# A change to a kernel

A Trainium2 kernel in raw Bass. Each change is traced through the code before it is run; then its result is given, and at the end why.

## The inputs

From the reference program:

~~~python
kernel_name = 'mk_dlrm_tower_d1_rec_r8_9929d6'
~~~

The reference program's inputs, by name, type and shape:

~~~text
dense_ctx: float32 [1024, 16]
ids: int32 [1024, 32]
tbl_0: float32 [12500, 32]
tbl_1: float32 [1250, 32]
tbl_2: float32 [125000, 32]
tbl_3: float32 [12500, 32]
tbl_4: float32 [12500, 32]
tbl_5: float32 [12500, 32]
tbl_6: float32 [1000, 32]
tbl_7: float32 [125000, 32]
tbl_8: float32 [125000, 32]
tbl_9: float32 [12500, 32]
tbl_10: float32 [1000, 32]
tbl_11: float32 [1000, 32]
tbl_12: float32 [1000, 32]
tbl_13: float32 [1000, 32]
tbl_14: float32 [1000, 32]
tbl_15: float32 [1250, 32]
tbl_16: float32 [125000, 32]
tbl_17: float32 [1250, 32]
tbl_18: float32 [1000, 32]
tbl_19: float32 [125000, 32]
tbl_20: float32 [125000, 32]
tbl_21: float32 [125000, 32]
tbl_22: float32 [1000, 32]
tbl_23: float32 [1250, 32]
tbl_24: float32 [1250, 32]
tbl_25: float32 [12500, 32]
tbl_26: float32 [1250, 32]
tbl_27: float32 [1250, 32]
tbl_28: float32 [1000, 32]
tbl_29: float32 [1000, 32]
tbl_30: float32 [1000, 32]
tbl_31: float32 [1250, 32]
W_top1: float32 [145, 512]
b_top1: float32 [512]
W_top2: float32 [512, 256]
b_top2: float32 [256]
W_top3: float32 [256, 1]
L0_rec_W0: float32 [128, 1024]
L0_rec_b0: float32 [128]
L0_rec_W1: float32 [128, 2048]
L0_rec_b1: float32 [128]
L0_rec_W2: float32 [1, 2048]
L0_rec_b2: float32 [1]
~~~

## The kernel

This version passes the check below.

~~~python
from contextlib import ExitStack
import concourse.bass as bass
from concourse import mybir
F32 = mybir.dt.float32
F32R = mybir.dt.float32r
I32 = mybir.dt.int32
ALU = mybir.AluOpType
ACT = mybir.ActivationFunctionType
AX_X = mybir.AxisListType.X
P = 128
BANK = 512
BATCH, FIELDS, DIM = 1024, 32, 32
HID = 64
CHUNK = 1024
ROWS = CHUNK // DIM
CHUNKS = BATCH * DIM // CHUNK
QUADS = P // FIELDS
PART = CHUNK // QUADS
GATHERS = PART // DIM
ROLLS = 4
H_ROLL = 16
UNROLL = 4
PAIR = 2
PAIRS0 = ROLLS // PAIR
PAIRS1 = ROLLS
RING = 3
SPLIT_RING = 2
DENSE = 16
TOP1, TOP2 = 512, 256
M1, M2 = TOP1 // P, TOP2 // P
def x_shift(quad, b):
    return ROLLS * quad + b
def first0(c):
    return (c - 1) * (PAIRS0 + PAIRS1) + PAIRS0 if not isinstance(c, int) or c > 0 else 0
def first1(c):
    return c * (PAIRS0 + PAIRS1) + PAIRS0 + (0 if is_last(c) else PAIRS0)
def slot0(c):
    return first0(c) % RING if isinstance(c, int) else first0(1) % RING
def slot1(c):
    return first1(c) % RING if isinstance(c, int) else first1(1) % RING
def is_last(c):
    return isinstance(c, int) and c == CHUNKS - 1
def not_first(c, n=1):
    return not isinstance(c, int) or c >= n
assert (PAIRS0 + PAIRS1) % RING == 0 and PAIRS1 % SPLIT_RING == 0
def build_tower(nc, gather_ids, row_base, table, w0, w0_swapped, w1_whole, w1_split, w2, b0, b1, b2,
                dense_t, wt1a, wt1b, bt1, wt2, bt2, wt3, out):
    with ExitStack() as ctx:
        def sb(name, shape, dt=F32):
            return ctx.enter_context(nc.sbuf_tensor(name, shape, dt))
        def psum(name, cols):
            return ctx.enter_context(nc.psum_tensor(name, [P, cols], F32))
        def sem(name):
            return ctx.enter_context(nc.semaphore(name))
        x_dram = nc.dram_tensor("x_dram", [CHUNKS, 2, FIELDS, CHUNK], F32).ap()
        w0_sb = sb("w0_sb", [P, ROLLS + QUADS, P])
        w1_sb = sb("w1_sb", [P, PAIRS1 * PAIR, P])
        w1_hi = sb("w1_hi", [P, PAIRS1 * PAIR, P], F32R)
        w1_lo = sb("w1_lo", [P, PAIRS1 * PAIR, P], F32R)
        w2_sb = sb("w2_sb", [P, QUADS, HID])
        b0_sb = sb("b0_sb", [P, 1])
        b1_sb = sb("b1_sb", [P, 1])
        b2_sb = sb("b2_sb", [P, 1])
        half_ones = sb("half_ones", [P, FIELDS])
        wt1a_sb = sb("wt1a_sb", [P, TOP1])
        wt1b_sb = sb("wt1b_sb", [1 + DENSE, TOP1])
        wt2_sb = sb("wt2_sb", [P, M1, TOP2])
        wt3_sb = sb("wt3_sb", [P, M2])
        bt1_sb = sb("bt1_sb", [P, M1])
        bt2_sb = sb("bt2_sb", [P, M2])
        ids_sb = sb("ids_sb", [P, CHUNKS * GATHERS], I32)
        base_sb = sb("base_sb", [P, UNROLL * GATHERS], I32)
        rows_sb = sb("rows_sb", [P, UNROLL * GATHERS], I32)
        gathered = sb("gathered", [P, UNROLL, PART])
        x_part = sb("x_part", [P, 2, PART])
        x_part16 = sb("x_part16", [P, 2, PART])
        x_base = sb("x_base", [P, 2, CHUNK])
        x_roll = sb("x_roll", [P, 2, ROLLS, CHUNK])
        h_roll = sb("h_roll", [P, 2, ROLLS, CHUNK])
        pairs16 = sb("pairs16", [P, 2, PART])
        prod = sb("prod", [P, RING, PAIR, CHUNK])
        raw = sb("raw", [P, PAIR, CHUNK])
        prod_hi = sb("prod_hi", [P, SPLIT_RING, PAIR, CHUNK], F32R)
        prod_lo = sb("prod_lo", [P, SPLIT_RING, PAIR, CHUNK], F32R)
        direct = sb("direct", [P, 2, CHUNK])
        h2 = sb("h2", [P, 2, BANK])
        h2v = sb("h2v", [P, UNROLL, BANK])
        z2_sb = sb("z2_sb", [P, BANK])
        z2_sum = sb("z2_sum", [P, CHUNKS // UNROLL * (BANK // DIM)])
        top_a = sb("top_a", [P, BATCH])
        top_b = sb("top_b", [1 + DENSE, BATCH])
        w0_swap = h2v[:, 0:2, :].rearrange("p a (t n) -> p (a t) n", n=P)
        w1_raw = h2v[:, 2:4, :].rearrange("p a (t n) -> p (a t) n", n=P)
        mlp1 = h_roll[:, 0, :, :]
        mlp2 = x_roll[:, 0, 0:M2, :]
        y_sb = direct[0:1, 0, :]
        z0_ps = psum("z0_ps", CHUNK)
        z1_ps = psum("z1_ps", CHUNK)
        v_ps = psum("v_ps", BANK)
        z2_ps = psum("z2_ps", BANK)
        mlp_ps = psum("mlp_ps", 2 * BANK)
        ids_loaded = sem("ids_loaded")
        rows_made = sem("rows_made")
        gather_done = [sem(f"gather_done{u}") for u in range(UNROLL)]
        x_stored = [sem(f"x_stored{s}") for s in range(2)]
        x_base_loaded = [sem(f"x_base_loaded{s}") for s in range(2)]
        x_roll_loaded = [[sem(f"x_roll_loaded{s}_{b}") for b in range(ROLLS)] for s in range(2)]
        w0_loaded = sem("w0_loaded")
        w1_loaded = sem("w1_loaded")
        biases_loaded = sem("biases_loaded")
        mlp_loaded = sem("mlp_loaded")
        w0_ready = sem("w0_ready")
        w1_hi_ready = sem("w1_hi_ready")
        w1_ready = sem("w1_ready")
        ones_zeroed = sem("ones_zeroed")
        ones_ready = sem("ones_ready")
        pairs16_ready = sem("pairs16_ready")
        prod_ready = sem("prod_ready")
        prod_used = sem("prod_used")
        raw_ready = sem("raw_ready")
        hi_ready = sem("hi_ready")
        lo_ready = sem("lo_ready")
        split_used = sem("split_used")
        v_done = sem("v_done")
        z2_done = sem("z2_done")
        h1_ready = sem("h1_ready")
        h1_rolled = [sem(f"h1_rolled{s}") for s in range(2)]
        direct0_ready = sem("direct0_ready")
        direct1_ready = sem("direct1_ready")
        h2_ready = sem("h2_ready")
        h2v_ready = sem("h2v_ready")
        direct_summed = sem("direct_summed")
        z2_relu = sem("z2_relu")
        z2_summed = sem("z2_summed")
        z2_row = sem("z2_row")
        mlp_done = sem("mlp_done")
        mlp_relu = sem("mlp_relu")
        y_ready = sem("y_ready")
        y_stored = sem("y_stored")
        def wait(eng, s, value):
            if not isinstance(value, int) or value > 0:
                eng.wait_ge(s, value)
        def settled(eng, value):
            return value if isinstance(value, int) else eng.snap(eng.to_reg(value))
        def over_chunks(eng, step):
            groups = CHUNKS // UNROLL
            for u in range(UNROLL):
                step(u, u, 0)
            with eng.Fori(1, groups - 1) as group:
                for u in range(UNROLL):
                    step(group * UNROLL + u, u, group)
            for u in range(UNROLL):
                step((groups - 1) * UNROLL + u, u, groups - 1)
        block = ctx.enter_context(nc.Block())
        @block.gpsimd
        def _(pool):
            pool.dma_start(ids_sb[:, :], gather_ids).then_inc(ids_loaded, 16)
            pool.dma_start(base_sb[:, :], row_base).then_inc(ids_loaded, 16)
            nc.gpsimd.memset(half_ones[:, :], 0.0).then_inc(ones_zeroed, 1)
            pool.wait_ge(ones_zeroed, 1)
            nc.gpsimd.memset(half_ones[0:HID, 0:1], 1.0).then_inc(ones_ready, 1)
            nc.gpsimd.memset(half_ones[HID:P, 1:2], 1.0).then_inc(ones_ready, 1)
            pool.wait_ge(ids_loaded, 32)
            pool.wait_ge(ones_ready, 2)
            def gather_group(group):
                cols = UNROLL * GATHERS
                made = settled(pool, group + 1)
                for u in range(UNROLL):
                    wait(pool, gather_done[u], 16 * GATHERS * group)
                    if not isinstance(group, int):
                        pool.wait_ge(x_stored[u % 2], 16 * (group * UNROLL + u - UNROLL - u % 2 + 2))
                nc.gpsimd.tensor_tensor(rows_sb[:, :], ids_sb[:, bass.ds(group * cols, cols)], base_sb[:, :],
                                        ALU.add).then_inc(rows_made, 1)
                pool.wait_ge(ids_loaded, 32)
                pool.wait_ge(rows_made, made)
                for u in range(UNROLL):
                    for g in range(GATHERS):
                        col = u * GATHERS + g
                        nc.gpsimd.indirect_dma_start(
                            gathered[:, u, g * DIM:(g + 1) * DIM], None, table,
                            bass.IndirectOffsetOnAxis(ap=rows_sb[:, col:col + 1], axis=0),
                        ).then_inc(gather_done[u], 16)
            gather_group(0)
            with pool.Fori(1, CHUNKS // UNROLL) as group:
                gather_group(group)
        @block.sync
        def _(sp):
            def store_x(c, u):
                at = c * (2 * FIELDS * CHUNK)
                sp.wait_ge(gather_done[u], 16 * GATHERS * ((c - u) // UNROLL + 1) if isinstance(c, int)
                           else (c - u) * (16 * GATHERS // UNROLL) + 16 * GATHERS)
                for copy in range(2):
                    to = bass.AP(x_dram.tensor, at + copy * (FIELDS * CHUNK),
                                 [[PART, QUADS], [CHUNK, FIELDS], [1, PART]])
                    sp.dma_start(to, gathered[:, u, :]).then_inc(x_stored[u % 2], 16)
            def load_x(c, u):
                s = u % 2
                at = c * (2 * FIELDS * CHUNK)
                reuses = not_first(c, 2)
                stored = settled(sp, 16 * (c - s + 2))
                if reuses:
                    before = settled(sp, c - 1)
                    products0_before = settled(sp, first0(c - 2) + PAIRS0)
                    products1_before = [settled(sp, first1(c - 2) + b + 1) for b in range(ROLLS)]
                sp.wait_ge(x_stored[s], stored)
                if reuses:
                    sp.wait_ge(v_done, before)
                    sp.wait_ge(pairs16_ready, before)
                    sp.wait_ge(prod_ready, products0_before)
                sp.dma_start(x_base[:, s, :], bass.AP(x_dram.tensor, at, [[0, QUADS], [CHUNK, FIELDS], [1, CHUNK]])
                             ).then_inc(x_base_loaded[s], 16)
                sp.dma_start(x_part[:, s, :], bass.AP(x_dram.tensor, at,
                                                      [[PART, QUADS], [CHUNK, FIELDS], [1, PART]])
                             ).then_inc(x_base_loaded[s], 16)
                sp.dma_start(x_part16[:, s, :], bass.AP(x_dram.tensor, at + FIELDS // 2 * CHUNK,
                                                        [[PART, QUADS], [CHUNK, FIELDS], [1, PART]])
                             ).then_inc(x_base_loaded[s], 16)
                for b in range(ROLLS):
                    if reuses:
                        sp.wait_ge(prod_ready, products1_before[b])
                    src = bass.AP(x_dram.tensor, at + x_shift(0, b) * CHUNK,
                                  [[x_shift(1, 0) * CHUNK, QUADS], [CHUNK, FIELDS], [1, CHUNK]])
                    sp.dma_start(x_roll[:, s, b, :], src).then_inc(x_roll_loaded[s][b], 16)
            store_x(0, 0)
            def step(c, u, group):
                if not is_last(c):
                    store_x(c + 1, (u + 1) % UNROLL)
                load_x(c, u)
            over_chunks(sp, step)
        @block.vector
        def _(dve):
            dve.wait_ge(w0_loaded, 32)
            nc.vector.tensor_tensor(w0_sb[:, :, :], w0_sb[:, :, :], w0_swap[:, :, :], ALU.add).then_inc(w0_ready, 1)
            def twice(ap):
                return ap.unsqueeze(1).to_broadcast([P, PAIR, CHUNK])
            def whole(n, slot, in0, in1):
                wait(dve, prod_used, n - RING + 1)
                nc.vector.tensor_tensor(prod[:, slot % RING, :, :], in0, in1, ALU.mult).then_inc(prod_ready, 1)
            def products0(c, u):
                s = u % 2
                dve.wait_ge(x_base_loaded[s], (c - s + 2) * 24)
                if not_first(c, 2):
                    dve.wait_ge(prod_used, first0(c - 2) + PAIRS0)
                nc.vector.tensor_tensor(pairs16[:, s, :], x_part[:, s, :], x_part16[:, s, :], ALU.mult
                                        ).then_inc(pairs16_ready, 1)
                for k in range(PAIRS0):
                    for b in range(k * PAIR, (k + 1) * PAIR):
                        dve.wait_ge(x_roll_loaded[s][b], (c - s + 2) * 8)
                    whole(first0(c) + k, slot0(c) + k, twice(x_base[:, s, :]), x_roll[:, s, k * PAIR:(k + 1) * PAIR, :])
            def split_product(c, s, b):
                wait(dve, lo_ready, c * PAIRS1 + b)
                nc.vector.tensor_tensor(raw[:, :, :], h_roll[:, s, PAIR:2 * PAIR, :], twice(x_roll[:, s, b, :]), ALU.mult
                                        ).then_inc(raw_ready, 1)
            def split_rest(c, b):
                dve.wait_ge(hi_ready, c * PAIRS1 + b + 1)
                nc.vector.tensor_tensor(prod_lo[:, b % SPLIT_RING, :, :], raw[:, :, :], prod_hi[:, b % SPLIT_RING, :, :],
                                        ALU.subtract).then_inc(lo_ready, 1)
            def layer2(c, u, group):
                dve.wait_ge(v_done, c + 1)
                dve.wait_ge(h2_ready, 2 * (c + 1))
                wait(dve, z2_done, group)
                nc.vector.tensor_tensor(h2v[:, u, :], v_ps[:, :], h2[:, u % 2, :], ALU.mult).then_inc(h2v_ready, 1)
            def sum_direct(c, u):
                dve.wait_ge(direct0_ready, c + 1)
                dve.wait_ge(direct1_ready, c + 1)
                nc.vector.tensor_reduce(top_a[:, bass.ds(c * ROWS, ROWS)],
                                        direct[:, u % 2, :].rearrange("p (r d) -> p r d", d=DIM),
                                        AX_X, ALU.add).then_inc(direct_summed, 1)
            def sum_z2(group):
                dve.wait_ge(z2_relu, group + 1)
                cols = BANK // DIM
                nc.vector.tensor_reduce(z2_sum[:, bass.ds(group * cols, cols)],
                                        z2_sb[:, :].rearrange("p (r d) -> p r d", d=DIM),
                                        AX_X, ALU.add).then_inc(z2_summed, 1)
            def step(c, u, group):
                s = u % 2
                if not is_last(c):
                    products0(c + 1, (u + 1) % UNROLL)
                dve.wait_ge(h1_ready, 2 * (c + 1))
                dve.wait_ge(h1_rolled[s], (c - s + 2) * (16 * (ROLLS - 1)))
                for b in range(ROLLS):
                    split_product(c, s, b)
                    whole(first1(c) + b, slot1(c) + b, h_roll[:, s, 0:PAIR, :], twice(x_roll[:, s, b, :]))
                    if b == 1 and not_first(c):
                        layer2(c - 1, (u - 1) % UNROLL, group if u else group - 1)
                        sum_direct(c - 1, (u - 1) % UNROLL)
                    if b == 2 and u == 1 and not_first(c, UNROLL):
                        sum_z2(group - 1)
                    split_rest(c, b)
            products0(0, 0)
            dve.wait_ge(w1_loaded, 48)
            nc.vector.tensor_copy(w1_hi[:, :, :], w1_raw).then_inc(w1_hi_ready, 1)
            dve.wait_ge(w1_hi_ready, 1)
            nc.vector.tensor_tensor(w1_lo[:, :, :], w1_raw, w1_hi[:, :, :], ALU.subtract).then_inc(w1_ready, 1)
            over_chunks(dve, step)
            layer2(CHUNKS - 1, UNROLL - 1, CHUNKS // UNROLL - 1)
            sum_direct(CHUNKS - 1, UNROLL - 1)
            sum_z2(CHUNKS // UNROLL - 1)
        @block.tensor
        def _(pe):
            def mm(*args, **kw):
                return nc.tensor.matmul(*args, **kw)
            def over_banks(ps, weights, tile, start=False, stop=False):
                for j in range(CHUNK // BANK):
                    cols = slice(j * BANK, (j + 1) * BANK)
                    last = mm(ps[:, cols], weights, tile[:, cols], start=start, stop=stop)
                return last
            def whole(ps, n, slot, weights, start=False, stop=False):
                pe.wait_ge(prod_ready, n + 1)
                over_banks(ps, weights[:, 0, :], prod[:, slot % RING, 0, :], start=start)
                return over_banks(ps, weights[:, 1, :], prod[:, slot % RING, 1, :], stop=stop).then_inc(prod_used, 1)
            def split(ps, c, b, stop=False):
                pe.wait_ge(lo_ready, c * PAIRS1 + b + 1)
                slot = b % SPLIT_RING
                for k in range(PAIR):
                    t = b * PAIR + k
                    over_banks(ps, w1_hi[:, t, :], prod_hi[:, slot, k, :])
                    over_banks(ps, w1_hi[:, t, :], prod_lo[:, slot, k, :])
                    last = over_banks(ps, w1_lo[:, t, :], prod_hi[:, slot, k, :], stop=stop and k == PAIR - 1)
                return last.then_inc(split_used, 1)
            def layer0(c, u):
                s = u % 2
                wait(pe, h1_ready, 2 * c)
                wait(pe, direct0_ready, c)
                whole(z0_ps, first0(c), slot0(c), w0_sb[:, 0:PAIR, :], start=True)
                pe.wait_ge(pairs16_ready, c + 1)
                for q in range(QUADS):
                    mm(z0_ps[:, q * PART:(q + 1) * PART], w0_sb[:, ROLLS + q, :], pairs16[:, s, :],
                       start=False, stop=False)
                for k in range(1, PAIRS0):
                    whole(z0_ps, first0(c) + k, slot0(c) + k, w0_sb[:, k * PAIR:(k + 1) * PAIR, :],
                          stop=k == PAIRS0 - 1)
            def layer2_v(c, u):
                wait(pe, h2v_ready, c)
                for q in range(QUADS):
                    half, at = divmod(q * PART, BANK)
                    last = mm(v_ps[half * HID:(half + 1) * HID, at:at + PART], w2_sb[:, q, :],
                              x_part[:, u % 2, :], start=True, stop=True)
                last.then_inc(v_done, 1)
            def layer2_sum(h2v_count, z2_relu_count):
                pe.wait_ge(h2v_ready, h2v_count)
                wait(pe, z2_relu, z2_relu_count)
                for u in range(UNROLL):
                    last = mm(z2_ps[FIELDS * u:FIELDS * (u + 1), :], half_ones[:, :], h2v[:, u, :],
                              start=True, stop=True)
                last.then_inc(z2_done, 1)
            def step(c, u, group):
                if not is_last(c):
                    layer0(c + 1, (u + 1) % UNROLL)
                wait(pe, h2_ready, 2 * c)
                wait(pe, direct1_ready, c)
                for b in range(ROLLS):
                    whole(z1_ps, first1(c) + b, slot1(c) + b, w1_sb[:, b * PAIR:(b + 1) * PAIR, :], start=b == 0)
                    split(z1_ps, c, b, stop=b == ROLLS - 1)
                    if b == 1:
                        layer2_v(c, u)
                    if b == 2 and u == 0 and not_first(c):
                        layer2_sum(c, group - 1)
            pe.wait_ge(w0_ready, 1)
            layer0(0, 0)
            pe.wait_ge(w1_ready, 1)
            pe.wait_ge(ones_ready, 2)
            over_chunks(pe, step)
            layer2_sum(CHUNKS, CHUNKS // UNROLL - 1)
            pe.wait_ge(mlp_loaded, 16 * 7)
            pe.wait_ge(direct_summed, CHUNKS)
            pe.wait_ge(z2_row, 16 * 2 * UNROLL)
            n = 0
            halves = BATCH // BANK
            for j in range(halves):
                for m in range(M1):
                    wait(pe, mlp_relu, n - 1)
                    to = mlp_ps[:, n % 2 * BANK:(n % 2 + 1) * BANK]
                    cols = slice(j * BANK, (j + 1) * BANK)
                    mm(to, wt1a_sb[:, m * P:(m + 1) * P], top_a[:, cols], start=True, stop=False)
                    mm(to, wt1b_sb[:, m * P:(m + 1) * P], top_b[:, cols], start=False, stop=True
                       ).then_inc(mlp_done, 1)
                    n += 1
            for j in range(halves):
                pe.wait_ge(mlp_relu, (j + 1) * M1)
                for m in range(M2):
                    wait(pe, mlp_relu, n - 1)
                    for k in range(M1):
                        last = mm(mlp_ps[:, n % 2 * BANK:(n % 2 + 1) * BANK], wt2_sb[:, k, m * P:(m + 1) * P],
                                  mlp1[:, k, j * BANK:(j + 1) * BANK], start=k == 0, stop=k == M1 - 1)
                    last.then_inc(mlp_done, 1)
                    n += 1
            for j in range(halves):
                pe.wait_ge(mlp_relu, halves * M1 + (j + 1) * M2)
                wait(pe, mlp_relu, n - 1)
                for k in range(M2):
                    last = mm(mlp_ps[0:1, n % 2 * BANK:(n % 2 + 1) * BANK], wt3_sb[:, k:k + 1],
                              mlp2[:, k, j * BANK:(j + 1) * BANK], start=k == 0, stop=k == M2 - 1)
                last.then_inc(mlp_done, 1)
                n += 1
        @block.scalar
        def _(act):
            act.dma_start(w0_sb[:, :, :], w0).then_inc(w0_loaded, 16)
            act.dma_start(w0_swap[:, :, :], w0_swapped).then_inc(w0_loaded, 16)
            act.dma_start(b0_sb[:, :], b0).then_inc(biases_loaded, 16)
            act.dma_start(b1_sb[:, :], b1).then_inc(biases_loaded, 16)
            act.dma_start(b2_sb[:, :], b2).then_inc(biases_loaded, 16)
            act.dma_start(w1_raw, w1_split).then_inc(w1_loaded, 16)
            act.dma_start(w1_sb[:, :, :], w1_whole).then_inc(w1_loaded, 16)
            act.dma_start(w2_sb[:, :, :], w2).then_inc(w1_loaded, 16)
            act.dma_start(wt1a_sb[:, :], wt1a).then_inc(mlp_loaded, 16)
            act.dma_start(wt1b_sb[:, :], wt1b).then_inc(mlp_loaded, 16)
            act.dma_start(wt2_sb[:, :, :], wt2).then_inc(mlp_loaded, 16)
            act.dma_start(wt3_sb[:, :], wt3).then_inc(mlp_loaded, 16)
            act.dma_start(bt1_sb[:, :], bt1).then_inc(mlp_loaded, 16)
            act.dma_start(bt2_sb[:, :], bt2).then_inc(mlp_loaded, 16)
            act.dma_start(top_b[1:1 + DENSE, :], dense_t).then_inc(mlp_loaded, 16)
            def relu0(c, u):
                s = u % 2
                act.wait_ge(prod_used, first0(c) + PAIRS0)
                if not_first(c, 2):
                    act.wait_ge(prod_ready, first1(c - 2) + PAIRS1)
                for half in range(2):
                    nc.scalar.activation(h_roll[half * HID:(half + 1) * HID, s, 0, :], z0_ps[0:HID, :], ACT.Relu,
                                         bias=b0_sb[0:HID, :]).then_inc(h1_ready, 1)
                wait(act, direct_summed, c - 1)
                nc.scalar.activation(direct[0:HID, s, :], z0_ps[HID:P, :], ACT.Relu,
                                     bias=b0_sb[HID:P, :]).then_inc(direct0_ready, 1)
                act.wait_ge(h1_ready, 2 * (c + 1))
                for a in range(1, ROLLS):
                    r = H_ROLL * a
                    act.dma_start(h_roll[0:P - r, s, a, :], h_roll[r:P, s, 0, :]).then_inc(h1_rolled[s], 16)
                    act.dma_start(h_roll[P - r:P, s, a, :], h_roll[0:r, s, 0, :]).then_inc(h1_rolled[s], 16)
            def relu1(c, u):
                s = u % 2
                act.wait_ge(split_used, (c + 1) * PAIRS1)
                wait(act, h2v_ready, c - 1)
                for half in range(2):
                    nc.scalar.activation(h2[half * HID:(half + 1) * HID, s, :],
                                         z1_ps[0:HID, half * BANK:(half + 1) * BANK], ACT.Relu,
                                         bias=b1_sb[0:HID, :]).then_inc(h2_ready, 1)
                nc.scalar.activation(direct[HID:P, s, :], z1_ps[HID:P, :], ACT.Relu,
                                     bias=b1_sb[HID:P, :]).then_inc(direct1_ready, 1)
            def relu2(done, summed):
                act.wait_ge(z2_done, done)
                wait(act, z2_summed, summed)
                nc.scalar.activation(z2_sb[:, :], z2_ps[:, :], ACT.Relu, bias=b2_sb[:, :]).then_inc(z2_relu, 1)
            def round_products(c, b):
                act.wait_ge(raw_ready, c * PAIRS1 + b + 1)
                wait(act, split_used, c * PAIRS1 + b + 1 - SPLIT_RING)
                nc.scalar.copy(prod_hi[:, b % SPLIT_RING, :, :], raw[:, :, :]).then_inc(hi_ready, 1)
            def step(c, u, group):
                round_products(c, 0)
                if not_first(c):
                    relu1(c - 1, (u - 1) % UNROLL)
                round_products(c, 1)
                if not is_last(c):
                    relu0(c + 1, (u + 1) % UNROLL)
                round_products(c, 2)
                round_products(c, 3)
                if u == 0 and not_first(c):
                    relu2(group, group - 1)
            act.wait_ge(biases_loaded, 48)
            relu0(0, 0)
            over_chunks(act, step)
            relu1(CHUNKS - 1, UNROLL - 1)
            relu2(CHUNKS // UNROLL, CHUNKS // UNROLL - 1)
            act.wait_ge(z2_summed, CHUNKS // UNROLL)
            row = top_b[0:1, :].rearrange("p (g u h r) -> p u h g r", u=UNROLL, h=2, r=BANK // DIM)
            for u in range(UNROLL):
                for half in range(2):
                    p = FIELDS * u + half
                    act.dma_start(row[:, u, half, :, :],
                                  z2_sum[p:p + 1, :].rearrange("p (g r) -> p g r", r=BANK // DIM)
                                  ).then_inc(z2_row, 16)
            act.wait_ge(mlp_loaded, 16 * 7)
            act.wait_ge(prod_ready, first1(CHUNKS - 1) + PAIRS1)
            n = 0
            halves = BATCH // BANK
            for j in range(halves):
                for m in range(M1):
                    act.wait_ge(mlp_done, n + 1)
                    nc.scalar.activation(mlp1[:, m, j * BANK:(j + 1) * BANK],
                                         mlp_ps[:, n % 2 * BANK:(n % 2 + 1) * BANK], ACT.Relu,
                                         bias=bt1_sb[:, m:m + 1]).then_inc(mlp_relu, 1)
                    n += 1
            for j in range(halves):
                for m in range(M2):
                    act.wait_ge(mlp_done, n + 1)
                    nc.scalar.activation(mlp2[:, m, j * BANK:(j + 1) * BANK],
                                         mlp_ps[:, n % 2 * BANK:(n % 2 + 1) * BANK], ACT.Relu,
                                         bias=bt2_sb[:, m:m + 1]).then_inc(mlp_relu, 1)
                    n += 1
            for j in range(halves):
                act.wait_ge(mlp_done, n + 1)
                nc.scalar.copy(y_sb[:, j * BANK:(j + 1) * BANK],
                               mlp_ps[0:1, n % 2 * BANK:(n % 2 + 1) * BANK]).then_inc(y_ready, 1)
                n += 1
            act.wait_ge(y_ready, halves)
            act.dma_start(out.rearrange("b o -> o b"), y_sb[:, :]).then_inc(y_stored, 16)
            act.wait_ge(y_stored, 16)
def lay_out(inputs):
    import numpy as np
    a = {k: np.asarray(v) for k, v in inputs.items()}
    tables = [a[f"tbl_{f}"] for f in range(FIELDS)]
    first_row = np.cumsum([0] + [t.shape[0] for t in tables[:-1]]).astype(np.int32)
    r = np.arange(P)
    quad, i = r // FIELDS, r % FIELDS
    arrays = {"table": np.concatenate(tables, axis=0)}
    arrays["gather_ids"] = a["ids"].reshape(CHUNKS, QUADS, GATHERS, FIELDS).transpose(1, 3, 0, 2).reshape(P, -1)
    arrays["row_base"] = np.repeat(first_row[i][:, None], UNROLL * GATHERS, axis=1)
    w0 = a["L0_rec_W0"].reshape(P, FIELDS, FIELDS)
    w0_tiles = np.zeros((P, ROLLS + QUADS, P), w0.dtype)
    w0_swapped = np.zeros_like(w0_tiles)
    for b in range(ROLLS):
        j = (i + x_shift(quad, b)) % FIELDS
        w0_tiles[:, b, :] = w0[:, i, j].T
        keep = r[i != j]
        w0_swapped[keep, b, :] = w0[:, j[keep], i[keep]].T
    low = np.arange(FIELDS // 2)
    for q in range(QUADS):
        w0_tiles[q * FIELDS + low, ROLLS + q, :] = w0[:, low, low + FIELDS // 2].T
        w0_swapped[q * FIELDS + low, ROLLS + q, :] = w0[:, low + FIELDS // 2, low].T
    arrays["w0"], arrays["w0_swapped"] = w0_tiles, w0_swapped
    w1 = a["L0_rec_W1"].reshape(P, HID, FIELDS)
    for name, copies in (("w1_whole", range(0, PAIR)), ("w1_split", range(PAIR, ROLLS))):
        arrays[name] = np.stack([w1[:, (r + H_ROLL * k) % HID, (i + x_shift(quad, b)) % FIELDS].T
                                 for b in range(ROLLS) for k in copies], axis=1)
    w2 = a["L0_rec_W2"].reshape(HID, FIELDS)
    w2_tiles = np.zeros((P, QUADS, HID), w2.dtype)
    for q in range(QUADS):
        w2_tiles[q * FIELDS:(q + 1) * FIELDS, q, :] = w2.T
    arrays["w2"] = w2_tiles
    arrays["b0"], arrays["b1"] = a["L0_rec_b0"][:, None], a["L0_rec_b1"][:, None]
    arrays["b2"] = np.repeat(a["L0_rec_b2"][:, None], P, axis=0)
    arrays["dense_t"] = a["dense_ctx"].T
    arrays["wt1a"], arrays["wt1b"] = a["W_top1"][:P], a["W_top1"][P:]
    arrays["bt1"] = a["b_top1"].reshape(M1, P).T
    arrays["wt2"] = a["W_top2"].reshape(M1, P, TOP2).transpose(1, 0, 2)
    arrays["bt2"] = a["b_top2"].reshape(M2, P).T
    arrays["wt3"] = a["W_top3"].reshape(M2, P).T
    return {k: np.ascontiguousarray(v) for k, v in arrays.items()}
_ORDER = ["gather_ids", "row_base", "table", "w0", "w0_swapped", "w1_whole", "w1_split", "w2", "b0", "b1", "b2",
          "dense_t", "wt1a", "wt1b", "bt1", "wt2", "bt2", "wt3"]
def kernel(**inputs):
    import numpy as _np
    import concourse.bacc as _bacc
    from concourse import mybir as _mybir
    from concourse.bass_utils import run_bass_kernel_spmd as _run
    nc = _bacc.Bacc("TRN2", target_bir_lowering=False, num_devices=1)
    laid = lay_out(inputs)
    arrays, args = {}, []
    for name in _ORDER:
        arrays[f"in_{name}"] = laid[name]
        args.append(nc.dram_tensor(f"in_{name}", laid[name].shape, _mybir.dt.from_np(laid[name].dtype),
                                   kind="ExternalInput").ap())
    out = nc.dram_tensor("out_y", (BATCH, 1), _mybir.dt.from_np(_np.dtype("float32")), kind="ExternalOutput").ap()
    build_tower(nc, *args, out)
    r = _run(nc, [arrays], core_ids=[0])
    return r.results[0]["out_y"]
~~~

## The check

Each version is built for the chip and then run in the instruction-level simulator with its race detector on. The run must end, and the outputs must be finite and agree with the reference within bounds. A version can fail by a data race, a semaphore race, a deadlock, NaN or inf, wrong values, a read of memory that it has not written, or a refusal by the build. The simulator fills memory that was never written with NaN and refuses most reads of bytes that still belong to an earlier tile.

## Change 1, to the kernel above

~~~diff
--- before.py
+++ after.py
@@ -63,7 +63,7 @@
         b2_sb = sb("b2_sb", [P, 1])
         half_ones = sb("half_ones", [P, FIELDS])
         wt1a_sb = sb("wt1a_sb", [P, TOP1])
-        wt1b_sb = sb("wt1b_sb", [1 + DENSE, TOP1])
+        wt1b_sb = sb("wt1b_sb", [P, TOP1])
         wt2_sb = sb("wt2_sb", [P, M1, TOP2])
         wt3_sb = sb("wt3_sb", [P, M2])
         bt1_sb = sb("bt1_sb", [P, M1])
@@ -88,7 +88,7 @@
         z2_sb = sb("z2_sb", [P, BANK])
         z2_sum = sb("z2_sum", [P, CHUNKS // UNROLL * (BANK // DIM)])
         top_a = sb("top_a", [P, BATCH])
-        top_b = sb("top_b", [1 + DENSE, BATCH])
+        top_b = sb("top_b", [P, BATCH])
         w0_swap = h2v[:, 0:2, :].rearrange("p a (t n) -> p (a t) n", n=P)
         w1_raw = h2v[:, 2:4, :].rearrange("p a (t n) -> p (a t) n", n=P)
         mlp1 = h_roll[:, 0, :, :]
@@ -99,6 +99,7 @@
         v_ps = psum("v_ps", BANK)
         z2_ps = psum("z2_ps", BANK)
         mlp_ps = psum("mlp_ps", 2 * BANK)
+        mlp_banks = [t[:, k * BANK:(k + 1) * BANK] for t in (z0_ps, z1_ps, mlp_ps) for k in range(2)]
         ids_loaded = sem("ids_loaded")
         rows_made = sem("rows_made")
         gather_done = [sem(f"gather_done{u}") for u in range(UNROLL)]
@@ -114,6 +115,7 @@
         w1_ready = sem("w1_ready")
         ones_zeroed = sem("ones_zeroed")
         ones_ready = sem("ones_ready")
+        top_b_zeroed = sem("top_b_zeroed")
         pairs16_ready = sem("pairs16_ready")
         prod_ready = sem("prod_ready")
         prod_used = sem("prod_used")
@@ -151,15 +153,22 @@
                     step(group * UNROLL + u, u, group)
             for u in range(UNROLL):
                 step((groups - 1) * UNROLL + u, u, groups - 1)
+        def rows_of_z2(eng, half):
+            eng.wait_ge(z2_summed, CHUNKS // UNROLL)
+            row = top_b[0:1, :].rearrange("p (g u h r) -> p u h g r", u=UNROLL, h=2, r=BANK // DIM)
+            for u in range(UNROLL):
+                p = FIELDS * u + half
+                eng.dma_start(row[:, u, half, :, :], z2_sum[p:p + 1, :].rearrange("p (g r) -> p g r", r=BANK // DIM)
+                              ).then_inc(z2_row, 16)
         block = ctx.enter_context(nc.Block())
         @block.gpsimd
         def _(pool):
-            pool.dma_start(ids_sb[:, :], gather_ids).then_inc(ids_loaded, 16)
-            pool.dma_start(base_sb[:, :], row_base).then_inc(ids_loaded, 16)
             nc.gpsimd.memset(half_ones[:, :], 0.0).then_inc(ones_zeroed, 1)
             pool.wait_ge(ones_zeroed, 1)
             nc.gpsimd.memset(half_ones[0:HID, 0:1], 1.0).then_inc(ones_ready, 1)
             nc.gpsimd.memset(half_ones[HID:P, 1:2], 1.0).then_inc(ones_ready, 1)
+            nc.gpsimd.memset(top_b[:, :], 0.0).then_inc(top_b_zeroed, 1)
+            pool.wait_ge(top_b_zeroed, 1)
             pool.wait_ge(ids_loaded, 32)
             pool.wait_ge(ones_ready, 2)
             def gather_group(group):
@@ -221,12 +230,14 @@
                     src = bass.AP(x_dram.tensor, at + x_shift(0, b) * CHUNK,
                                   [[x_shift(1, 0) * CHUNK, QUADS], [CHUNK, FIELDS], [1, CHUNK]])
                     sp.dma_start(x_roll[:, s, b, :], src).then_inc(x_roll_loaded[s][b], 16)
-            store_x(0, 0)
             def step(c, u, group):
-                if not is_last(c):
-                    store_x(c + 1, (u + 1) % UNROLL)
+                store_x(c, u)
                 load_x(c, u)
+            sp.dma_start(ids_sb[:, :], gather_ids).then_inc(ids_loaded, 16)
+            sp.dma_start(base_sb[:, :], row_base).then_inc(ids_loaded, 16)
             over_chunks(sp, step)
+            sp.wait_ge(top_b_zeroed, 1)
+            rows_of_z2(sp, 1)
         @block.vector
         def _(dve):
             dve.wait_ge(w0_loaded, 32)
@@ -362,34 +373,44 @@
             pe.wait_ge(ones_ready, 2)
             over_chunks(pe, step)
             layer2_sum(CHUNKS, CHUNKS // UNROLL - 1)
+            halves = BATCH // BANK
+            banks = len(mlp_banks)
+            def free_bank(n):
+                wait(pe, mlp_relu, n - banks + 1)
+                return mlp_banks[n % banks]
+            def top1_a(n):
+                j, m = divmod(n, M1)
+                mm(free_bank(n), wt1a_sb[:, m * P:(m + 1) * P], top_a[:, j * BANK:(j + 1) * BANK],
+                   start=True, stop=False)
+            def top1_b(n):
+                j, m = divmod(n, M1)
+                mm(mlp_banks[n % banks], wt1b_sb[:, m * P:(m + 1) * P], top_b[:, j * BANK:(j + 1) * BANK],
+                   start=False, stop=True).then_inc(mlp_done, 1)
             pe.wait_ge(mlp_loaded, 16 * 7)
             pe.wait_ge(direct_summed, CHUNKS)
+            pe.wait_ge(h2_ready, 2 * CHUNKS)
+            for n in range(banks):
+                top1_a(n)
             pe.wait_ge(z2_row, 16 * 2 * UNROLL)
-            n = 0
-            halves = BATCH // BANK
-            for j in range(halves):
-                for m in range(M1):
-                    wait(pe, mlp_relu, n - 1)
-                    to = mlp_ps[:, n % 2 * BANK:(n % 2 + 1) * BANK]
-                    cols = slice(j * BANK, (j + 1) * BANK)
-                    mm(to, wt1a_sb[:, m * P:(m + 1) * P], top_a[:, cols], start=True, stop=False)
-                    mm(to, wt1b_sb[:, m * P:(m + 1) * P], top_b[:, cols], start=False, stop=True
-                       ).then_inc(mlp_done, 1)
-                    n += 1
+            for n in range(halves * M1):
+                if n >= banks:
+                    top1_a(n)
+                top1_b(n)
+            n = halves * M1
             for j in range(halves):
                 pe.wait_ge(mlp_relu, (j + 1) * M1)
                 for m in range(M2):
-                    wait(pe, mlp_relu, n - 1)
+                    to = free_bank(n)
                     for k in range(M1):
-                        last = mm(mlp_ps[:, n % 2 * BANK:(n % 2 + 1) * BANK], wt2_sb[:, k, m * P:(m + 1) * P],
+                        last = mm(to, wt2_sb[:, k, m * P:(m + 1) * P],
                                   mlp1[:, k, j * BANK:(j + 1) * BANK], start=k == 0, stop=k == M1 - 1)
                     last.then_inc(mlp_done, 1)
                     n += 1
             for j in range(halves):
                 pe.wait_ge(mlp_relu, halves * M1 + (j + 1) * M2)
-                wait(pe, mlp_relu, n - 1)
+                to = free_bank(n)
                 for k in range(M2):
-                    last = mm(mlp_ps[0:1, n % 2 * BANK:(n % 2 + 1) * BANK], wt3_sb[:, k:k + 1],
+                    last = mm(to[0:1, :], wt3_sb[:, k:k + 1],
                               mlp2[:, k, j * BANK:(j + 1) * BANK], start=k == 0, stop=k == M2 - 1)
                 last.then_inc(mlp_done, 1)
                 n += 1
@@ -409,6 +430,7 @@
             act.dma_start(wt3_sb[:, :], wt3).then_inc(mlp_loaded, 16)
             act.dma_start(bt1_sb[:, :], bt1).then_inc(mlp_loaded, 16)
             act.dma_start(bt2_sb[:, :], bt2).then_inc(mlp_loaded, 16)
+            act.wait_ge(top_b_zeroed, 1)
             act.dma_start(top_b[1:1 + DENSE, :], dense_t).then_inc(mlp_loaded, 16)
             def relu0(c, u):
                 s = u % 2
@@ -460,14 +482,7 @@
             over_chunks(act, step)
             relu1(CHUNKS - 1, UNROLL - 1)
             relu2(CHUNKS // UNROLL, CHUNKS // UNROLL - 1)
-            act.wait_ge(z2_summed, CHUNKS // UNROLL)
-            row = top_b[0:1, :].rearrange("p (g u h r) -> p u h g r", u=UNROLL, h=2, r=BANK // DIM)
-            for u in range(UNROLL):
-                for half in range(2):
-                    p = FIELDS * u + half
-                    act.dma_start(row[:, u, half, :, :],
-                                  z2_sum[p:p + 1, :].rearrange("p (g r) -> p g r", r=BANK // DIM)
-                                  ).then_inc(z2_row, 16)
+            rows_of_z2(act, 0)
             act.wait_ge(mlp_loaded, 16 * 7)
             act.wait_ge(prod_ready, first1(CHUNKS - 1) + PAIRS1)
             n = 0
@@ -476,20 +491,20 @@
                 for m in range(M1):
                     act.wait_ge(mlp_done, n + 1)
                     nc.scalar.activation(mlp1[:, m, j * BANK:(j + 1) * BANK],
-                                         mlp_ps[:, n % 2 * BANK:(n % 2 + 1) * BANK], ACT.Relu,
+                                         mlp_banks[n % len(mlp_banks)], ACT.Relu,
                                          bias=bt1_sb[:, m:m + 1]).then_inc(mlp_relu, 1)
                     n += 1
             for j in range(halves):
                 for m in range(M2):
                     act.wait_ge(mlp_done, n + 1)
                     nc.scalar.activation(mlp2[:, m, j * BANK:(j + 1) * BANK],
-                                         mlp_ps[:, n % 2 * BANK:(n % 2 + 1) * BANK], ACT.Relu,
+                                         mlp_banks[n % len(mlp_banks)], ACT.Relu,
                                          bias=bt2_sb[:, m:m + 1]).then_inc(mlp_relu, 1)
                     n += 1
             for j in range(halves):
                 act.wait_ge(mlp_done, n + 1)
                 nc.scalar.copy(y_sb[:, j * BANK:(j + 1) * BANK],
-                               mlp_ps[0:1, n % 2 * BANK:(n % 2 + 1) * BANK]).then_inc(y_ready, 1)
+                               mlp_banks[n % len(mlp_banks)][0:1, :]).then_inc(y_ready, 1)
                 n += 1
             act.wait_ge(y_ready, halves)
             act.dma_start(out.rearrange("b o -> o b"), y_sb[:, :]).then_inc(y_stored, 16)
@@ -529,7 +544,8 @@
     arrays["b0"], arrays["b1"] = a["L0_rec_b0"][:, None], a["L0_rec_b1"][:, None]
     arrays["b2"] = np.repeat(a["L0_rec_b2"][:, None], P, axis=0)
     arrays["dense_t"] = a["dense_ctx"].T
-    arrays["wt1a"], arrays["wt1b"] = a["W_top1"][:P], a["W_top1"][P:]
+    arrays["wt1a"] = a["W_top1"][:P]
+    arrays["wt1b"] = np.pad(a["W_top1"][P:], ((0, P - 1 - DENSE), (0, 0)))
     arrays["bt1"] = a["b_top1"].reshape(M1, P).T
     arrays["wt2"] = a["W_top2"].reshape(M1, P, TOP2).transpose(1, 0, 2)
     arrays["bt2"] = a["b_top2"].reshape(M2, P).T
~~~

### Trace

**Step 1. Hunks.**
- `wt1b_sb` and `top_b` grow from 17 to 128 partitions.
- `mlp_banks`: six PSUM banks, two each from `z0_ps`, `z1_ps`, `mlp_ps`.
- New semaphore `top_b_zeroed`.
- New helper `rows_of_z2(eng, half)`: waits `z2_summed >= 8`, then four DMAs from `z2_sum` into `top_b[0:1]`, each adding 16 to `z2_row`.
- Pool: the `ids_sb` and `base_sb` DMAs leave; a memset of `top_b` and a wait on it arrive.
- SP: `store_x(c, u)` comes directly before `load_x(c, u)`; SP issues the id DMAs and ends with `rows_of_z2(sp, 1)`.
- PE: the MLP rotates over six banks; new wait `h2_ready >= 64`; six `top1_a` are issued early.
- ACT: waits `top_b_zeroed` before the `dense_t` DMA; calls `rows_of_z2(act, 0)`; reads `mlp_banks[n % 6]`.
- Host: `wt1b` is padded by 111 zero rows.

**Step 2. Shapes and space.** Do the wider tiles cost space? A row of `top_b` stays 4096 bytes and a row of `wt1b_sb` 2048 bytes; the allocator reserves a row on all 128 partitions either way, so nothing grows. `W_top1[P:]` filled a `[17, 512]` tile before, and 17 + 111 = 128 matches the new tile. `top1_b` contracts over 128 partitions on both operands and writes 512 fp32 columns, one bank. PSUM tensors are unchanged at 2+2+1+1+2 = 8 banks, and each `mlp_banks` slice starts at a multiple of 512 columns.

**Step 3. Writers of `top_b`.** Rows 17 to 127 come only from the memset, row 0 from eight DMAs, rows 1 to 16 from `dense_t`. Does the memset precede each DMA? ACT has `act.wait_ge(top_b_zeroed, 1)` before `dense_t`, and its row DMAs come later in the same stream, behind that wait. SP has `sp.wait_ge(top_b_zeroed, 1)`. PE reads after `mlp_loaded >= 112`, the full count of seven DMAs including `dense_t`, itself behind the memset. `z2_row` gets 4×16 from each engine, and PE waits for all 128. Half 0 and half 1 address disjoint columns through `h` and read partitions 0, 32, 64, 96 and 1, 33, 65, 97 after `z2_summed >= 8`. Zero rows times zero weights add nothing. The semaphore has one increment, so value 1 has one meaning.

**Step 4. Startup.** SP issues the id DMAs before any wait; Pool still waits `ids_loaded >= 32`, the full count. The memset depends on `ones_zeroed` only, so ACT's new wait always clears, and `w0`, biases and `w1` are issued ahead of it. The memset's Pool neighbours write `half_ones`, other bytes. No cycle forms.

**Step 5. SP order and `x_stored`.** Store c adds 32 to `x_stored[c % 2]`. `load_x` waits `16 * (c - s + 2)`: c=0 gives 32, c=1 gives 32, c=2 gives 64, c=31 gives 512, the total of 16 odd stores. Can store c+2 fill the count for store c? It is issued after load c has waited, so no. `store_x` waits `gather_done[u]`: 128 for c=0; in the loop `(c-u)*32 + 128`, 256 for group 1; 1024 for c=28. The new arguments keep `c - u = 4*group`.

**Step 6. Pool's wait on `x_stored`.** For group g it waits `16 * (4g + u - 4 - u%2 + 2)`: at g=1, 32, 32, 64, 64; the larger values are the full count of stores 0 to 3. Can the intermediate 32 be met by mixed increments? Store 2 is issued after load 0 waited for 32, so 32 means store 0 alone; the same holds for stores 1 and 3. Can store 4 overshoot 64? It needs `gather_done[0] >= 256`, which follows these waits. Deadlock? Group 1 needs store 3, which follows load 2, which waits `v_done >= 1`, `pairs16_ready >= 1` and `prod_ready` of chunk 0 up to `first1(0) + 4 = 8`. Those need chunks 0 and 1 only, already loaded. At g=7 the stores 24 to 27 depend likewise on chunks up to 25. The change lengthens the path without closing a loop.

**Step 7. Reusing `z0_ps`.** `top1_a(0)` and `(1)` overwrite it; its last readers are the three activations of `relu0(31)`. The last increments `direct0_ready`; `sum_direct(31)` waits `direct0_ready >= 32` and lifts `direct_summed` to 32, which PE awaits. The other two raise `h1_ready` to 64; DVE waits for it in step 31 before products that PE consumes through `prod_ready`. All three reads are therefore complete.

**Step 8. Reusing `z1_ps`.** `top1_a(2)` and `(3)` overwrite it. `relu1(31)` reads it in two activations on `h2_ready` (total 64) and one on `direct1_ready`. `pe.wait_ge(h2_ready, 2 * CHUNKS)` covers the first two, `direct_summed >= 32` the third. The remaining PSUM read, `relu2`, is on `z2_ps`, a bank outside the rotation. `top_a` is whole at `direct_summed >= 32`, `wt1a_sb` at `mlp_loaded`.

**Step 9. Six open groups.** Does one `start=True` spoil another group? The Trainium skill, "PSUM — Partial Sum Buffer", states that a first matmul clears the written-bits only in the bank holding its output. n=0 to 5 use six banks, and each `top1_b(n)` accumulates on bits set by its `top1_a(n)`. No other matmul into that bank lies between. `free_bank` asks for n−5 ≤ 0 here and emits no wait.

**Step 10. Rotation by hand.**
- n=6, bank 0: waits `mlp_relu >= 1`, the relu of n=0. n=7, bank 1: `>= 2`.
- Layer 2, n=8, 9 (banks 2, 3): `>= 4`, then 3 and 4; relus of n=2, 3 are done, and `mlp1` half 0 comes from n=0 to 3.
- n=10, 11 (banks 4, 5): `>= 8` covers `mlp1` half 1 and both banks.
- Layer 3, n=12 (bank 0): `>= 10`, covering `mlp2` half 0 (n=8, 9) and the reader n=6. n=13 (bank 1): `>= 12`, the total of 12 increments, covering reader n=7.

ACT waits `mlp_done >= n + 1`; increments come once per n in order, and the Trainium skill, "TensorE: Matmul & The Clock Gate", states that matmuls complete in program order. ACT and PE index by the same `n % 6`. While ACT reads bank n%6, PE writes only other banks until the relu's increment. The copy at n=12 reads bank 0 while n=13 writes bank 1.

**Step 11. Aliases and the end.** `mlp1` and `mlp2` alias `h_roll` and `x_roll`. ACT keeps `prod_ready >= 192` (`first1(31)` = 186 + 2, plus 4). The last `split_product` precedes through `lo_ready`, awaited by PE before any `mlp_done`. `x_part` and `direct` are not touched anew; `y_sb` is written after `direct_summed`. The removed ACT block carried the `z2_summed` wait, which the helper keeps. SP's last DMAs land before PE passes `z2_row >= 128`, so before the output is stored.

**Step 12. Forecast.** No fault was found. The riskiest new access is the early `top1_a(2)` and `(3)` write into `z1_ps` against the reads of `relu1(31)`; `pe.wait_ge(h2_ready, 2 * CHUNKS)` with `pe.wait_ge(direct_summed, CHUNKS)` closes it. Next is the `top_b` memset, closed by the `top_b_zeroed` waits. The version is expected to pass.

Verdict before the run: it passes the check (chance of passing: 88 in 100).

### Result

The version failed with a data race.

~~~text
RaceCondition: Serialization hazard (Pool instruction with Q7 core 0 writing SBUF partitions 64-79 then Pool instruction with Q7 core 4 writing SBUF partitions 64-79): the earlier instruction is Pool instruction #7 and engine Pool is only synchronized with Pool instructions through #5 when the current instruction issues; two Q7 cores both reading, or both writing, the same 16 SBUF partitions at the same time can corrupt data and hang the Pool engine (seen on trn2 hardware). Make the Pool engine wait for the earlier instruction's completion before it issues the current one.
Earlier instruction:
I-55 :  PL Memset out=[dt.float32@half_ones_set+2049:[[32, 64], [1, 1]]] mode=Const constant=1065353216  update:S[ones_ready]++1
Current instruction:
I-56 :  PL Memset out=[dt.float32@top_b_set:[[1024, 128], [1, 1024]]] mode=Const constant=0  update:S[top_b_zeroed]++1
~~~

## Trying a fix

Pool instruction #7, the earlier one, is I-55, the memset of `half_ones[HID:P, 1:2]`; +2049 is 64*32+1. The Q7 cores are counted from its start partition 64, so core 0 writes partitions 64-79. The current I-56, the added `top_b` memset, starts at partition 0, so core 4 writes 64-79. Nothing waits between them: Pool is synchronized only through #5, likely the zeroing memset awaited through `ones_zeroed`. Step 4 compared bytes, but this hazard needs only shared partitions. The change put the memset before `pool.wait_ge(ones_ready, 2)`. Both `ones_ready` increments must be awaited before `top_b` is set. Moving that existing wait does this without a new semaphore. The later `tensor_tensor` already follows the `top_b_zeroed` wait; no other printed Pool pair needs mending.

~~~diff
--- before.py
+++ after.py
@@ -168,8 +168,8 @@
             nc.gpsimd.memset(half_ones[0:HID, 0:1], 1.0).then_inc(ones_ready, 1)
             nc.gpsimd.memset(half_ones[HID:P, 1:2], 1.0).then_inc(ones_ready, 1)
+            pool.wait_ge(ones_ready, 2)
             nc.gpsimd.memset(top_b[:, :], 0.0).then_inc(top_b_zeroed, 1)
             pool.wait_ge(top_b_zeroed, 1)
             pool.wait_ge(ids_loaded, 32)
-            pool.wait_ge(ones_ready, 2)
             def gather_group(group):
                 cols = UNROLL * GATHERS
~~~

Two increments exist and both come from memsets ahead of the moved wait, so it clears and covers I-55 and its predecessor before `top_b` is written. No count or size changes, and no cycle can form. The remaining risk is a second fault hidden by this early stop, in the new SP store order or the six-bank rotation; the recount of steps 5 to 10 finds the waits there sufficient, so a pass is likely. Chance of passing: 90 in 100.

The patched version passed the check.

The run confirms that moving `pool.wait_ge(ones_ready, 2)` above the `top_b` memset cures the fault, and that no second fault showed in the check; the patched version was not run on a chip. It keeps the whole change. It gives up the overlap of the `top_b` memset with the two ones-memsets. Placing that memset below the wait's old position would also serve, but behind `ids_loaded`.

## Why change 1 failed

The deciding rule comes from the message: two Q7 cores may not both write, or both read, the same 16 partitions at once, even in different tensors. Shared partitions alone, which the text of the try names as enough, do not make the hazard: different cores must serve them. `half_ones[0:HID, 0:1]` starts at partition 0 as `top_b` does, so the same cores serve the shared partitions there, and only I-55 is at fault. The Trainium skill, "GPSIMD Engine Reference", states that consecutive Pool instructions are no barrier between cores. Before the change the two ones-memsets covered disjoint partitions, and the `ones_ready` wait preceded the next Pool compute instruction. The message reports possible corruption and a hang, seen on trn2 hardware.

The trace in hindsight. Step 4 reached the pair and dismissed it: "The memset's Pool neighbours write `half_ones`, other bytes." It assumed that Pool instructions on different tensors need no ordering, and compared neither partition ranges nor start partitions. The same step noted "The memset depends on `ones_zeroed` only", which is the missing order itself, but used it only to rule out a deadlock.

The new memset stood above `pool.wait_ge(ones_ready, 2)`. That wait guards no read of `half_ones` on Pool, so its purpose was worth a question.

Step 12's "No fault was found" and its ranking of risks fall with step 4. The counts in steps 5, 6, 10 and 11 recount correctly (512, 1024, 8, 10, 12, 192). The trace named no second fault.

To carry over. When a Pool compute instruction is added, compare its partition ranges and start partitions with those of the earlier ones that may still be running, not only the tensors. If both write, or both read, shared partitions from different starts, check that a wait that covers the earlier one, or an explicit drain, stands between them.
